# A change to a kernel

A Trainium2 kernel in raw Bass. Each change is traced through the code before it is run; then its result is given, and at the end why.

## The inputs

From the reference program:

~~~python
kernel_name = 'mk_decoder_preln_d1_seqx_r2_2f8133'
~~~

The reference program's inputs, by name, type and shape:

~~~text
x: float32 [32, 256, 512]
ctx_1024: float32 [32, 256, 512]
L0_xattn_w_sim: float32 [1536]
L0_xattn_b_sim: float32 [1]
L0_xattn_W_qv: float32 [2048, 512]
L0_xattn_b_qv: float32 [512]
L0_ffn_W_r: float32 [512, 512]
L0_ffn_W_k: float32 [512, 512]
L0_ffn_W_v: float32 [512, 512]
L0_ffn_mu_r: float32 [512]
L0_ffn_mu_k: float32 [512]
~~~

## The kernel

This version passes the check below. Parts that the changes do not touch are left out, as marked.

~~~python
from contextlib import ExitStack
import concourse.bass as bass
from concourse import mybir
ACT = mybir.ActivationFunctionType
ALU = mybir.AluOpType
AX = mybir.AxisListType
F32 = mybir.dt.float32
F32R = mybir.dt.float32r
P = 128
B, S, D = 32, 256, 512
H = 16
HD = D // H
TT = S // P
C = D // P
G = C
R = H // G
EPS = 1e-5
SCALE = HD ** -0.5
SHIFT = D * SCALE / 2
MERGE_ORDER = [2, 3, 0, 1]
LATE = {"pre": -1, "att": 0, "xa": 1, "ffn": 2}
FILLS = {
    "T0": [("eT0", "xa"), ("yT0", "ffn"), ("sim", "xa"), ("aT", "xa"), ("ub", "xa"),
           ("xT0", "pre")],
    "T1": [("eT1", "xa"), ("pv0", "att"), ("pv1", "att"),
           ("pv2", "att"), ("pv3", "att"), ("xT1", "pre")],
    "D0": [("cT0", "xa"), ("yT1", "ffn"), ("k0", "ffn"), ("r0", "ffn"), ("r1", "ffn"), ("hq0", "xa"), ("h0", "xa")],
    "D1": [("cT1", "xa"), ("k1", "ffn"), ("v0", "ffn"), ("v1", "ffn"), ("hq1", "xa"), ("h1", "xa")],
}
BANK = {name: bank for bank, fills in FILLS.items() for name, _ in fills}
BANKS = list(FILLS)
TMP_USES = [("ew", "xa", "ew", 2, 2), ("xk", "ffn", "xk", 2, 2), ("e_w1", "xa", "e_w1", TT, TT),
            ("xr", "ffn", "xr", 2, 2), ("ka", "ffn", "ka", 2, 2), ("hc", "xa", "hc", C, C), ("eh", "xa", "eh", 2, 2),
            ("weff", "xa", "weff", C, C)]
SETUP_FILLS = {"D0": 6, "D1": 6}
def fill_number(name, i):
    fills = FILLS[BANK[name]]
    at = [f for f, _ in fills].index(name)
    through = [LATE[stage] - (n <= at) for n, (_, stage) in enumerate(fills)]
    if isinstance(i, int):
        return SETUP_FILLS.get(BANK[name], 0) + sum(min(max(i - late, 0), B) for late in through)
    return i * len(fills) + (SETUP_FILLS.get(BANK[name], 0) - sum(through))
def build(nc, x, ctx_in, w_sim, b_sim, w_qv, b_qv, w_r, w_k, w_v, mu_r, mu_k, out):
    with ExitStack() as stack:
        def sb(name, shape, dt=F32):
            return stack.enter_context(nc.sbuf_tensor(name, shape, dt))
        def sem(name):
            return stack.enter_context(nc.semaphore(name))
# ... lines 49 to 67 left out
        x2 = sb("x2", [P, TT, D])
# ... lines 69 to 79 left out
        area_c = sb("area_c", [P, 2 * C * S], F32R)
# ... lines 81 to 84 left out
        def pair(area, n, width, base=0, step=C * S):
            return [area[:, base + h * step:base + h * step + n * width].rearrange("p (c s) -> p c s", c=n)
                    for h in range(2)]
        cT, kaT, ewT, ehT = (pair(t, C, S) for t in (area_c, area_k, area_e, area_e))
# ... lines 89 to 107 left out
        ps = {n: stack.enter_context(nc.psum_tensor(n, [P, D], F32)) for n in BANKS}
        ps_scores = stack.enter_context(nc.psum_tensor("ps_scores", [P, R, D], F32))
        filled = {n: sem(f"filled_{n}") for n in BANKS}
        drained = {n: sem(f"drained_{n}") for n in BANKS}
        x_loaded, ctx_loaded, x1_loaded, out_stored = map(sem, ("x_loaded", "ctx_loaded", "x1_loaded", "out_stored"))
        small_loaded, w_turned, w_split, wqv_loaded = map(sem, ("small_loaded", "w_turned", "w_split", "wqv_loaded"))
        stage_loaded = [sem(f"stage_loaded_{n}") for n in range(4)]
        w_hi, consts_ready, ident_zero = map(sem, ("w_hi", "consts_ready", "ident_zero"))
# ... lines 116 to 123 left out
        eT_hi, eT_split, cT_hi, xT_hi, aT_hi, hqT_hi = map(
            sem, ("eT_hi", "eT_split", "cT_hi", "xT_hi", "aT_hi", "hqT_hi"))
        KINDS = ("ew", "xk", "xr", "ka", "eh", "weff")
# ... lines 127 to 130 left out
        ew_rest_f = sem("ew_rest_f")
        ctx_hi, ctx_split = sem("ctx_hi"), sem("ctx_split")
        pool_passed, dve_passed, sp_passed = map(sem, ("pool_passed", "dve_passed", "sp_passed"))
        out_ready = sem("out_ready")
        neg_max_ready, a_exp, a_rsum_ready, a_normed, e_w1_ready, u_ready = map(
            sem, ("neg_max_ready", "a_exp", "a_rsum_ready", "a_normed", "e_w1_ready", "u_ready"))
        ub_max_ready, batt_ready, ub_rsum_ready, hc_ready = map(
            sem, ("ub_max_ready", "batt_ready", "ub_rsum_ready", "hc_ready"))
        def wait(eng, semaphore, value):
            if not isinstance(value, int) or value > 0:
                eng.wait_ge(semaphore, value)
        def wait_filled(eng, name, i):
            eng.wait_ge(filled[BANK[name]], fill_number(name, i))
        def wait_drained(eng, name, i):
            eng.wait_ge(drained[BANK[name]], fill_number(name, i))
        def stages(i):
            return {n for n, late in LATE.items() if 0 <= i - late < B}
        def wait_tmp(eng, kind, i):
            tmp_used = {**split, "hc": hc_ready, "e_w1": e_w1_ready}
            at = [use[0] for use in TMP_USES].index(kind)
            for n in range(at - 1, at - 1 - len(TMP_USES), -1):
                _, stage_name, count, upto, per = TMP_USES[n]
                j = i - (n < 0)
                if not isinstance(i, int) or stage_name in stages(j):
                    eng.wait_ge(tmp_used[count], per * (j - LATE[stage_name]) + upto)
                    return
        def half(bank_ap):
            return bank_ap.rearrange("p (c s) -> p c s", c=2)
        def steps(eng, step):
            first = max(LATE.values())
            last = B - 1 + min(LATE.values())
            for i in range(min(LATE.values()), first):
                step(i, stages(i))
            with eng.Fori(first, last + 1) as i:
                step(i, set(LATE))
            for i in range(last + 1, B + max(LATE.values())):
                step(i, stages(i))
        stage = [x1b[:], y[:], x2[:], eTf[:].rearrange("p (h c) s -> p h (c s)", h=2)]
        staged = [(n, h) for n in ("wkT", "wrT", "wvT", "wqv2", "wqv3") for h in range(2)]
        turned = ("wkT", "wrT", "wvT")
        def wait_staged(eng, n):
            eng.wait_ge(stage_loaded[n % len(stage)], 16 * (n // len(stage) + 1))
        def wait_stage_free(eng):
            eng.wait_ge(w_turned, len(turned))
            eng.wait_ge(w_split, len(staged) - 2 * len(turned))
        block = stack.enter_context(nc.Block())
        @block.sync
        def _(sp):
            xv = x.rearrange("b (t p) d -> b p t d", p=P)
            cv = ctx_in.rearrange("b (t p) d -> b p t d", p=P)
            ov = out.rearrange("b (t p) d -> b p t d", p=P)
            wqv = w_qv.rearrange("(q h c p) d -> q h p c d", q=4, h=2, p=P)
            dram = {"wkT": w_k, "wrT": w_r, "wvT": w_v}
            def load_staged(n):
                name, h = staged[n]
                if n >= len(stage):
                    sp.wait_ge(w_turned, (n - len(stage)) // 2 + 1)
                src = dram[name].rearrange("(h c p) d -> h p c d", h=2, p=P)[h] if name in turned else \
                    wqv[int(name[-1]) - 1, h]
                sp.dma_start(stage[n % len(stage)], src).then_inc(stage_loaded[n % len(stage)], 16)
            def step(i, on):
                p, n, m, l = i + 1, i, i - 1, i - 2
                if "pre" in on and "xa" not in on:
                    if p:
                        sp.wait_ge(normed["x"], TT * p)
                    sp.dma_start(x_in[:], xv[p]).then_inc(x_loaded, 16)
                if "att" in on:
                    wait(sp, normed["e"], TT * n)
                    wait(sp, x1b_ready, n)
                    sp.dma_start(x1[:], xv[n]).then_inc(x1_loaded, 16)
                if "pre" in on and "xa" in on:
                    wait_filled(sp, "eT1", i)
                    sp.sem_inc(sp_passed, 1)
                    sp.wait_ge(e_w1_ready, TT * (m + 1))
                    sp.dma_start(x_in[:], xv[p]).then_inc(x_loaded, 16)
                if "xa" in on and not (isinstance(m, int) and m == B - 1):
                    sp.wait_ge(ctx_split, m + 1)
                    sp.dma_start(ctx_sb[:], cv[m + 1]).then_inc(ctx_loaded, 16)
                if "ffn" in on:
                    for t in range(TT):
                        sp.wait_ge(out_ready, TT * l + t + 1)
                        sp.dma_start(ov[l][:, t], x2[:, t, :]).then_inc(out_stored, 16)
                if isinstance(i, int) and i == -1:
                    for n in range(len(stage)):
                        load_staged(n)
                    sp.dma_start(ctx_sb[:], cv[0]).then_inc(ctx_loaded, 16)
                if isinstance(i, int) and i == 0:
                    for n in range(len(stage), len(staged)):
                        load_staged(n)
                    for h in range(2):
                        sp.dma_start(wqv1[:, 2 * h:2 * h + 2, :], wqv[0, h]).then_inc(wqv_loaded, 16)
                        sp.dma_start(wqv4[:, 2 * h:2 * h + 2, :], wqv[3, h]).then_inc(wqv_loaded, 16)
            steps(sp, step)
            sp.wait_ge(out_stored, 16 * TT * B)
        @block.gpsimd
        def _(pool):
# ... lines 227 to 247 left out
            def root(n, b):
                pool.wait_ge(var_done[n], b + 1)
                pool.tensor_tensor(rstd[n][:], var[n][:], neg_half[:], ALU.pow).then_inc(rstd_done[n], 1)
            def mask(n, g):
                pool.wait_ge(probs_ready, G * n + g + 1)
                pool.sem_inc(pool_passed, 1)
                for k in range(TT):
                    diag = probs[:, :, 2 * k * P:(2 * k + 1) * P]
                    last = pool.affine_select(out=diag, in_=diag, compare_op=ALU.is_ge, fill=0.0, base=0,
                                              pattern=[[0, R], [1, P]], channel_multiplier=-1)
                last.then_inc(probs_masked, 1)
            def add_out(i, l, t):
                wait_drained(pool, f"v{t}", i)
                pool.tensor_tensor(x2[:, t, :], x2[:, t, :], y[:, t, :], ALU.add).then_inc(out_ready, 1)
            def step(i, on):
                p, n, m, l = i + 1, i, i - 1, i - 2
# ... lines 264 to 267 left out
                if "xa" in on:
# ... lines 269 to 276 left out
                    else:
                        wait_drained(pool, "h0", i - 1)
                        wait_drained(pool, "h1", i - 1)
                    for t in range(TT):
                        last = pool.tensor_tensor(x1b[:, t, :], x1[:, t, :], b_row[:], ALU.add)
                    last.then_inc(x1b_ready, 1)
                if "att" in on:
                    mask(n, 1)
                if "xa" in on:
                    for h in range(2):
                        pool.wait_ge(eT_hi, 2 * m + h + 1)
                        pool.tensor_tensor(eT[1][:, 2 * h:2 * h + 2, :], eTf[:, 2 * h:2 * h + 2, :],
                                           eT[0][:, 2 * h:2 * h + 2, :].bitcast(F32), ALU.subtract)\
                            .then_inc(eT_split, 1)
                    pool.wait_ge(ctx_loaded, 16 * (m + 1))
                    wait_filled(pool, "cT1", i)
                    if "ffn" in on:
                        wait_filled(pool, "k1", i)
                    pool.sem_inc(pool_passed, 1)
                    for t in range(TT):
                        last = pool.tensor_scalar(c_rows[0][:, t, :], ctx_sb[:, t, :], 1.0, 0.0, ALU.mult, ALU.add)
                    last.then_inc(ctx_hi, 1)
                    pool.wait_ge(ctx_hi, m + 1)
                    for t in range(TT):
                        last = pool.tensor_tensor(c_rows[1][:, t, :], ctx_sb[:, t, :],
                                                  c_rows[0][:, t, :].bitcast(F32), ALU.subtract)
                    last.then_inc(ctx_split, 1)
                if "att" in on:
                    mask(n, 2)
                if "pre" in on:
                    root("x", p)
                if "ffn" in on:
                    add_out(i, l, 0)
                if "att" in on:
                    mask(n, 3)
                if "ffn" in on:
                    add_out(i, l, 1)
                if "att" in on:
                    root("e", n)
            steps(pool, step)
        @block.scalar
        def _(act):
            def copy(dst, src):
                return act.activation(dst, src, ACT.Copy)
            def turned_hi(n):
                name = turned[n]
                for kc in range(C):
                    at = C * n + kc
                    bank = f"D{at % 2}"
                    act.wait_ge(filled[bank], at // 2 + 1)
                    act.activation(wT[name][0][:, kc, :], ps[bank][:], ACT.Copy,
                                   scale=0.5 if name == "wvT" else 1.0).then_inc(w_hi, 1)
            def staged_hi():
                for n in range(2 * len(turned), len(staged)):
                    name, h = staged[n]
                    dst = (wqv2 if name == "wqv2" else wqv3)[0]
                    wait_staged(act, n)
                    copy(dst[:, 2 * h:2 * h + 2, :], stage[n % len(stage)]).then_inc(w_hi, 1)
            act.wait_ge(consts_ready, 5)
            act.wait_ge(small_loaded, 7 * 16)
            def exp_scores(n, g):
                act.wait_ge(scores_ready, G * n + g + 1)
                if g:
                    wait_filled(act, f"pv{g - 1}", n)
                elif not isinstance(n, int) or n > 0:
                    wait_filled(act, f"pv{G - 1}", n - 1)
                act.activation(probs[:], ps_scores[:, :, 0:3 * P], ACT.Exp, bias=neg_shift[:], scale=SCALE)\
                    .then_inc(probs_ready, 1)
            def split_hi(kind, dst, b):
                for h in range(2):
                    act.wait_ge(f_ready[kind], 2 * b + h + 1)
                    copy(dst[0][:, 2 * h:2 * h + 2, :], half(tmp[h][:])).then_inc(hi_ready[kind], 1)
            def psum_hi(name, dst, done, i):
                for h in range(2):
                    wait_filled(act, f"{name}{h}", i)
                    copy(dst[0][:, 2 * h:2 * h + 2, :], half(ps[BANK[f"{name}{h}"]][:])).then_inc(done, 1)
            def step(i, on):
                p, n, m, l = i + 1, i, i - 1, i - 2
                def ew_hi(h):
                    copy(ewT[0][:, 2 * h:2 * h + 2, :], half(tmp[h][:])).then_inc(hi_ready["ew"], 1)
                def merged_hi(at):
                    act.wait_ge(f_ready["weff"], C * m + at + 1)
                    copy(weff[MERGE_ORDER[at]][0][:, 0, :], tmp[at % 2][:]).then_inc(hi_ready["weff"], 1)
                def tanh(t):
                    wait_filled(act, f"r{t}", i)
                    act.activation(y[:, t, :], ps[BANK[f"r{t}"]][:], ACT.Tanh, scale=0.5)\
                        .then_inc(drained[BANK[f"r{t}"]], 1)
                if "att" in on:
                    exp_scores(n, 0)
                first_step = isinstance(i, int) and i == 0
                if first_step:
                    turned_hi(0)
                if isinstance(i, int) and i == 1:
                    wait_stage_free(act)
                if "xa" in on:
                    for h in range(2):
                        wait_filled(act, f"eT{h}", i)
                        copy(eTf[:, 2 * h:2 * h + 2, :], half(ps[BANK[f"eT{h}"]][:]))\
                            .then_inc(drained[BANK[f"eT{h}"]], 1)
                if "xa" in on:
                    psum_hi("cT", cT, cT_hi, i)
                    wait_tmp(act, "ew", i)
                    wait_drained(act, "eT0", i)
                    for c in range(2):
                        last = act.activation(half(tmp[0][:])[:, c, :], eTf[:, c, :], ACT.Identity,
                                              bias=w2_col[:, c:c + 1], scale=w3_col[:, c:c + 1])
                    last.then_inc(f_ready["ew"], 1)
                    act.wait_ge(f_ready["ew"], m + 1)
                    ew_hi(0)
                    act.wait_ge(ew_rest_f, m + 1)
                    ew_hi(1)
                if "ffn" in on:
                    for h in range(2):
                        wait_filled(act, f"yT{h}", i)
                        copy(yT[:, 2 * h:2 * h + 2, 1:], half(ps[BANK[f"yT{h}"]][:]))\
                            .then_inc(drained[BANK[f"yT{h}"]], 1)
                if "ffn" in on:
                    split_hi("xk", xkT, l)
                if "att" in on:
                    exp_scores(n, 1)
                if first_step:
                    turned_hi(1)
                if "xa" in on:
                    wait_drained(act, "eT1", i)
                    for h in range(2):
                        copy(eT[0][:, 2 * h:2 * h + 2, :], eTf[:, 2 * h:2 * h + 2, :]).then_inc(eT_hi, 1)
                if "ffn" in on:
                    split_hi("xr", xrT, l)
                if "xa" in on:
                    wait_filled(act, "sim", i)
                    act.wait_ge(neg_max_ready, m + 1)
                    for t in range(TT):
                        last = act.activation(a[:, t, :], ps["T0"][:, t * S:(t + 1) * S], ACT.Exp,
                                              bias=neg_max[:, t:t + 1], accum_out=a_sum[:, t:t + 1])
                        last.then_inc(a_exp if t == 0 else drained[BANK["sim"]], 1)
                if "ffn" in on:
                    for h in range(2):
                        wait_filled(act, f"k{h}", i)
                        act.activation(y[:, h, :], ps[BANK[f"k{h}"]][:], ACT.Relu).then_inc(drained[BANK[f"k{h}"]], 1)
                    split_hi("ka", kaT, l)
                if "att" in on:
                    exp_scores(n, 2)
                if first_step:
                    turned_hi(2)
                if "xa" in on:
                    wait_filled(act, "aT", i)
                    copy(aT[0], half(ps[BANK["aT"]][:])).then_inc(aT_hi, 1)
                if "ffn" in on:
                    tanh(0)
                if "xa" in on:
                    act.wait_ge(ub_max_ready, m + 1)
                    act.activation(batt, ps[BANK["ub"]][:, 0:S], ACT.Exp, bias=ub_neg_max[:],
                                   accum_out=ub_sum[:]).then_inc(drained[BANK["ub"]], 1)
                if "ffn" in on:
                    tanh(1)
                if "att" in on:
                    exp_scores(n, 3)
                if first_step:
# ... lines 435 to 442 left out
                if "pre" in on:
                    for h in range(2):
                        wait_filled(act, f"xT{h}", i)
                        src = half(ps[BANK[f"xT{h}"]][:])
                        copy(xT_late[:, 2 * h:2 * h + 2, :], src[:, :, P:])
                        copy(xT[0][:, 2 * h:2 * h + 2, :], src).then_inc(xT_hi, 1)
            steps(act, step)
        @block.vector
        def _(dve):
            def turned_lo(n):
                name = turned[n]
                for kc in range(C):
                    at = C * n + kc
                    bank = f"D{at % 2}"
                    dve.wait_ge(w_hi, at + 1)
                    dve.scalar_tensor_tensor(wT[name][1][:, kc, :], ps[bank][:], 0.5 if name == "wvT" else 1.0,
                                             wT[name][0][:, kc, :].bitcast(F32), ALU.mult, ALU.subtract)\
                        .then_inc(drained[bank], 1)
            def staged_lo():
                for n in range(2 * len(turned), len(staged)):
                    name, h = staged[n]
                    dst = wqv2 if name == "wqv2" else wqv3
                    dve.wait_ge(w_hi, C * len(turned) + n - 2 * len(turned) + 1)
                    dve.tensor_tensor(dst[1][:, 2 * h:2 * h + 2, :], stage[n % len(stage)],
                                      dst[0][:, 2 * h:2 * h + 2, :].bitcast(F32), ALU.subtract).then_inc(w_split, 1)
            dve.wait_ge(small_loaded, 7 * 16)
            def psum_lo(name, dst, done, per, b, i):
                for h in range(2):
                    bank = BANK[f"{name}{h}"]
                    dve.wait_ge(done, per * b + h + 1)
                    dve.tensor_tensor(dst[1][:, 2 * h:2 * h + 2, :], half(ps[bank][:]),
                                      dst[0][:, 2 * h:2 * h + 2, :].bitcast(F32), ALU.subtract)\
                        .then_inc(drained[bank], 1)
            def split_lo(kind, dst, b):
                for h in range(2):
                    dve.wait_ge(hi_ready[kind], 2 * b + h + 1)
                    dve.tensor_tensor(dst[1][:, 2 * h:2 * h + 2, :], half(tmp[h][:]),
                                      dst[0][:, 2 * h:2 * h + 2, :].bitcast(F32), ALU.subtract)\
                        .then_inc(split[kind], 1)
            def layernorm_stats(n, src, b):
                for t in range(TT):
                    dve.bn_stats(stats[n][:, t, :], src[:, t, :]).then_inc(stats_done[n], 1)
                layernorm_moments(n, b)
            def layernorm_moments(n, b):
                dve.wait_ge(stats_done[n], TT * (b + 1))
                dve.sem_inc(dve_passed, 1)
                for t in range(TT):
                    dve.bn_aggr(moments[n][:, t, :], stats[n][:, t, :]).then_inc(moments_done[n], 1)
                dve.wait_ge(moments_done[n], TT * (b + 1))
                dve.tensor_scalar(var[n][:], moments[n][:, :, 1], EPS, None, ALU.add).then_inc(var_done[n], 1)
            def normalise(n, dst, src, b):
                dve.wait_ge(rstd_done[n], b + 1)
                for t in range(TT):
                    dve.tensor_scalar(dst(t), src(t), moments[n][:, t, 0:1], rstd[n][:, t:t + 1],
                                      ALU.subtract, ALU.mult).then_inc(normed[n], 1)
            def token_steps(b, i):
                wait_filled(dve, "yT1", i)
                for h in range(2):
                    wait_drained(dve, f"yT{h}", i)
                    dve.tensor_tensor(half(y[:, h, :]), yT[:, 2 * h:2 * h + 2, 1:], yT[:, 2 * h:2 * h + 2, 0:S],
                                      ALU.subtract).then_inc(steps_ready, 1)
            def mix(kind, b):
                for h in range(2):
                    dve.wait_ge(steps_ready, 2 * b + h + 1)
                    for c in range(2 * h, 2 * h + 2):
                        last = dve.scalar_tensor_tensor(half(tmp[h][:])[:, c % 2, :], half(y[:, h, :])[:, c % 2, :],
                                                        mu[kind][:, c:c + 1], yT[:, c, 0:S], ALU.mult, ALU.add)
                    last.then_inc(f_ready[kind], 1)
            def scale_values(n, g):
                wait_filled(dve, f"pv{g}", n)
                o = ps["T1"][:].rearrange("p (t r d) -> p t r d", t=TT, r=R)
                dve.reciprocal(r_den[:, g, :, :], o[:, :, :, HD]).then_inc(den_ready, 1)
                wait(dve, x1_ready, G * n + g)
                dve.wait_ge(den_ready, G * n + g + 1)
                dve.tensor_tensor(pv_scaled[:], o[:, :, :, 0:HD],
                                  r_den[:, g, :, :].unsqueeze(3).to_broadcast([P, TT, R, HD]), ALU.mult)\
                    .then_inc(drained[BANK[f"pv{g}"]], 1)
            def add_values(n, g):
                wait_drained(dve, f"pv{g}", n)
                if g == 0:
                    dve.wait_ge(x1_loaded, 16 * (n + 1))
                part = x1[:, :, g * P:(g + 1) * P].rearrange("p t (r d) -> p t r d", r=R)
                dve.tensor_tensor(part, part, pv_scaled[:], ALU.add).then_inc(x1_ready, 1)
            def attend(n, g):
                scale_values(n, g)
                add_values(n, g)
            def step(i, on):
                p, n, m, l = i + 1, i, i - 1, i - 2
                def gate(t):
                    wait_filled(dve, f"v{t}", i)
                    wait_drained(dve, f"r{t}", i)
                    dve.scalar_tensor_tensor(y[:, t, :], y[:, t, :], 1.0, ps[BANK[f"v{t}"]][:], ALU.add, ALU.mult)\
                        .then_inc(drained[BANK[f"v{t}"]], 1)
                def merge(at):
                    c = MERGE_ORDER[at]
                    dve.scalar_tensor_tensor(tmp[at % 2][:], wqv4[:, c, :], hc[:, c:c + 1], wqv1[:, c, :],
                                             ALU.mult, ALU.add).then_inc(f_ready["weff"], 1)
                def merged_lo(at):
                    dst = weff[MERGE_ORDER[at]]
                    dve.wait_ge(hi_ready["weff"], C * m + at + 1)
                    dve.tensor_tensor(dst[1][:, 0, :], tmp[at % 2][:], dst[0][:, 0, :].bitcast(F32),
                                      ALU.subtract).then_inc(split["weff"], 1)
                if "xa" in on:
                    wait_tmp(dve, "ew", i)
                    wait_drained(dve, "eT1", i)
                    for c in range(2, C):
                        last = dve.tensor_scalar(half(tmp[1][:])[:, c % 2, :], eTf[:, c, :], w3_col[:, c:c + 1],
                                                 w2_col[:, c:c + 1], ALU.mult, ALU.add)
                    last.then_inc(ew_rest_f, 1)
                if "ffn" in on:
                    wait(dve, out_ready, TT * l)
                    normalise("y", lambda t: y[:, t, :], lambda t: x2[:, t, :], l)
                if "xa" in on:
                    psum_lo("cT", cT, cT_hi, 2, m, i)
                if "ffn" in on:
                    token_steps(l, i)
                if "ffn" in on:
                    wait_tmp(dve, "xk", i)
                    mix("xk", l)
                    split_lo("xk", xkT, l)
                first_step = isinstance(i, int) and i == 0
                if isinstance(i, int) and i == 1:
                    wait_stage_free(dve)
                    dve.wait_ge(wqv_loaded, 4 * 16)
                if first_step:
                    turned_lo(0)
                if "att" in on:
                    scale_values(n, 0)
                if "xa" in on:
                    wait_tmp(dve, "e_w1", i)
                    dve.wait_ge(normed["e"], TT * (m + 1))
                    for t in range(TT):
                        dve.tensor_tensor_reduce(tmp[t][:], e[:, t, :], w1_row[:], 1.0, b_sim_col[:], ALU.mult,
                                                 ALU.add, e_w1[:, t:t + 1]).then_inc(e_w1_ready, 1)
                    wait_filled(dve, "sim", i)
                    dve.tensor_reduce(neg_max[:], half(ps["T0"][:]), AX.X, ALU.max, negate=True)\
                        .then_inc(neg_max_ready, 1)
                if "att" in on:
                    add_values(n, 0)
                if first_step:
                    turned_lo(1)
                if "ffn" in on:
                    wait_tmp(dve, "xr", i)
                    mix("xr", l)
                if "ffn" in on:
                    split_lo("xr", xrT, l)
                if "xa" in on:
                    wait_drained(dve, "sim", i)
                    dve.reciprocal(a_rsum[:], a_sum[:]).then_inc(a_rsum_ready, 1)
                    dve.wait_ge(e_w1_ready, TT * (m + 1))
# ... lines 593 to 596 left out
                            .then_inc(a_normed, 1)
                if "ffn" in on:
                    wait_tmp(dve, "ka", i)
                    for h in range(2):
                        wait_drained(dve, f"k{h}", i)
                        dve.tensor_tensor(tmp[h][:], y[:, h, :], y[:, h, :], ALU.mult).then_inc(f_ready["ka"], 1)
                    split_lo("ka", kaT, l)
                if "att" in on:
                    attend(n, 1)
                if first_step:
                    turned_lo(2)
                if "pre" in on:
                    dve.wait_ge(x_loaded, 16 * (p + 1))
                    layernorm_stats("x", x_in, p)
                if "xa" in on:
                    dve.wait_ge(aT_hi, m + 1)
                    dve.tensor_tensor(aT[1], half(ps[BANK["aT"]][:]), aT[0].bitcast(F32), ALU.subtract)\
                        .then_inc(drained[BANK["aT"]], 1)
                if "ffn" in on:
                    gate(0)
                if "xa" in on:
                    wait_filled(dve, "ub", i)
                    dve.tensor_reduce(ub_neg_max[:], ps[BANK["ub"]][:, 0:S], AX.X, ALU.max, negate=True)\
                        .then_inc(ub_max_ready, 1)
                if "att" in on:
# ... lines 622 to 633 left out
                if "xa" in on:
                    wait_tmp(dve, "eh", i)
                    for h in range(2):
# ... lines 637 to 640 left out
                        dve.tensor_tensor(tmp[h][:], ps[bank][:], eTf[:, 2 * h:2 * h + 2, :].rearrange(
                            "p c s -> p (c s)"), ALU.mult).then_inc(drained[bank], 1)
                    split_lo("eh", ehT, m)
                if first_step:
# ... lines 645 to 664 left out
                def add_features(t):
                    wait_filled(dve, f"h{t}", i)
                    dve.tensor_tensor(x2[:, t, :], ps[BANK[f"h{t}"]][:], x1b[:, t, :], ALU.add)\
                        .then_inc(drained[BANK[f"h{t}"]], 1)
                def stats_y(t):
                    wait_drained(dve, f"h{t}", i)
                    dve.bn_stats(stats["y"][:, t, :], x2[:, t, :]).then_inc(stats_done["y"], 1)
                if "xa" in on:
                    wait(dve, out_stored, 16 * TT * m)
                    dve.wait_ge(x1b_ready, m + 1)
                    add_features(0)
# ... lines 676 to 688 left out
        def _(pe):
            def transpose(dst, src, n=P):
                return pe.transpose(dst, src, ident[:])
            def product(dst, lhs, rhs, start, stop):
                return list(passes(dst, lhs, rhs, start, stop))[-1]
            def passes(dst, lhs, rhs, start, stop):
                for n, (x, w) in enumerate(((0, 0), (0, 1), (1, 0))):
                    yield pe.matmul(dst, lhs[x], rhs[w], start=start and n == 0, stop=stop and n == 2)
            def claim(name, i):
                pe.wait_ge(drained[BANK[name]], fill_number(name, i) - 1)
                return ps[BANK[name]]
            def parts(pair, *index):
                return [t[index] for t in pair]
            ALL = slice(None)
            pe.wait_ge(consts_ready, 5)
            def turn_weights(n):
                wait_staged(pe, 2 * n)
                wait_staged(pe, 2 * n + 1)
                for kc in range(C):
                    at = C * n + kc
                    bank = f"D{at % 2}"
                    wait(pe, drained[bank], at // 2)
                    for dc in range(C):
                        src = stage[(2 * n + dc // 2) % len(stage)][:, dc % 2, kc * P:(kc + 1) * P]
                        last = transpose(ps[bank][:, dc * P:(dc + 1) * P], src)
                    last.then_inc(filled[bank], 1)
                pe.wait_ge(filled[bank], at // 2 + 1)
                pe.sem_inc(w_turned, 1)
            def turn(name, src, i):
                for h in range(2):
                    dst = claim(f"{name}{h}", i)
                    for c in range(2 * h, 2 * h + 2):
                        for t in range(TT):
                            at = (c % 2) * S + t * P
                            last = transpose(dst[:, at:at + P], src(t, c))
                    last.then_inc(filled[BANK[f"{name}{h}"]], 1)
            def score_passes(n, g):
                if g:
                    pe.wait_ge(probs_ready, G * n + g)
                else:
                    wait(pe, probs_ready, G * n)
                for nth, (lhs, rhs) in enumerate(((0, 0), (0, 1), (1, 0))):
                    for r in range(R):
# ... lines 732 to 741 left out
            def head(k, h):
                v = xn[:, k, h * HD:(h + 1) * HD]
                return bass.AP(tensor=v.tensor, offset=v.offset, ap=[list(v.ap[0]), [D - h * HD, 2], [1, HD]])
            def value_blocks(n, g):
                name = f"pv{g}"
                dst = claim(name, n)
                pe.wait_ge(probs_masked, G * n + g + 1)
                for t in range(TT):
                    for r in range(R):
                        at = (t * R + r) * 2 * HD
                        for k in range(t + 1):
                            cols = slice((k + t) * P, (k + t + 1) * P)
                            last = pe.matmul(dst[:, at:at + 2 * HD], probs[:, r, cols], head(k, g * R + r),
                                             start=k == 0, stop=k == t)
                            if (t, r, k) == (TT - 1, R - 1, t):
                                last.then_inc(filled[BANK[name]], 1)
                            yield
            def go_on(work, count):
                for _ in range(count):
                    next(work, None)
            def finish(work):
                for _ in work:
                    pass
            NOTHING = iter(())
            def tokens_by(name, dst, x, w, t, start=True, stop=True, beside=NOTHING, count=0):
                for c in range(C):
                    for nth, last in enumerate(passes(dst[:], parts(x, ALL, c, slice(t * P, (t + 1) * P)), w(c),
                                                      start and c == 0, stop and c == C - 1)):
                        if stop and (c, nth) == (C - 1, 2):
                            last.then_inc(filled[BANK[name]], 1)
                        go_on(beside, count)
            def step(i, on):
                p, n, m, l = i + 1, i, i - 1, i - 2
                def weighted(name, source, weights, t, beside=NOTHING, count=0):
                    name = f"{name}{t}"
                    tokens_by(name, claim(name, i), source, lambda c: parts(wT[weights], ALL, c, ALL), t,
                              beside=beside, count=count)
                def features(t, lhs, rhs, start, stop, beside=NOTHING, count=0):
                    name = f"h{t}"
                    tokens_by(name, ps[BANK[name]], lhs, rhs, t, start, stop, beside, count)
                if "xa" in on:
                    pe.wait_ge(normed["e"], TT * (m + 1))
                    turn("eT", lambda t, c: e[:, t, c * P:(c + 1) * P], i)
                    pe.wait_ge(ctx_loaded, 16 * (m + 1))
                    turn("cT", lambda t, c: ctx_sb[:, t, c * P:(c + 1) * P], i)
                if "att" in on:
                    finish(score_passes(n, 1))
                if "ffn" in on:
                    pe.wait_ge(normed["y"], TT * (l + 1))
                    turn("yT", lambda t, c: y[:, t, c * P:(c + 1) * P], i)
                first_step = isinstance(i, int) and i == 0
                if first_step:
                    turn_weights(0)
                if "att" in on:
                    finish(value_blocks(n, 0))
                if first_step:
                    turn_weights(1)
                if "xa" in on:
                    pe.wait_ge(split["ew"], 2 * (m + 1))
                    wait_drained(pe, "cT1", i)
                    dst = claim("sim", i)
                    for t in range(TT):
                        for c in range(C):
                            last = product(dst[:, t * S:(t + 1) * S], parts(ewT, ALL, c, slice(t * P, (t + 1) * P)),
                                           parts(cT, ALL, c, ALL), c == 0, c == C - 1)
                    last.then_inc(filled[BANK["sim"]], 1)
                values1 = value_blocks(n, 1) if "att" in on else NOTHING
                if "ffn" in on:
                    pe.wait_ge(split["xk"], 2 * (l + 1))
                    for h in range(2):
                        dst = claim(f"k{h}", i)
                        for d in range(2 * h, 2 * h + 2):
                            for c in range(C):
                                for nth, last in enumerate(passes(dst[:, (d % 2) * S:(d % 2 + 1) * S],
                                                                  parts(wT["wkT"], ALL, c, slice(d * P, (d + 1) * P)),
                                                                  parts(xkT, ALL, c, ALL), c == 0, c == C - 1)):
                                    if (d, c, nth) == (2 * h + 1, C - 1, 2):
                                        last.then_inc(filled[BANK[f"k{h}"]], 1)
                                    if h and nth % 2 == 0:
                                        go_on(values1, 1)
# ... lines 822 to 829 left out
                if "xa" in on:
                    pe.wait_ge(a_normed, TT * (m + 1))
                    dst = claim("aT", i)
                    for j in range(TT):
                        for t in range(TT):
                            last = transpose(dst[:, j * S + t * P:j * S + (t + 1) * P], a[:, t, j * P:(j + 1) * P])
                    last.then_inc(filled[BANK["aT"]], 1)
                if "ffn" in on:
                    pe.wait_ge(split["ka"], 2 * (l + 1))
                    weighted("v", kaT, "wvT", 0)
                if "xa" in on:
                    pe.wait_ge(u_ready, m + 1)
                    dst = claim("ub", i)
                    for t in range(TT):
                        last = pe.matmul(dst[:, t * P:(t + 1) * P], u[:, t:t + 1].to_broadcast([P, P]), ident[:],
                                         start=True, stop=True)
                    last.then_inc(filled[BANK["ub"]], 1)
                if first_step:
                    turn_weights(2)
                values2 = value_blocks(n, 2) if "att" in on else NOTHING
                if "ffn" in on:
                    weighted("r", xrT, "wrT", 1, values2, 1)
                scores3 = score_passes(n, 3) if "att" in on else NOTHING
                if "ffn" not in on:
                    finish(scores3)
                finish(values2)
                if "ffn" in on:
                    weighted("v", kaT, "wvT", 1, scores3, 2)
                finish(scores3)
                if "xa" in on:
                    pe.wait_ge(ctx_split, m + 1)
                    wait_drained(pe, "aT", i)
                    for h in range(2):
                        dst = claim(f"hq{h}", i)
                        for c in range(2 * h, 2 * h + 2):
                            for j in range(TT):
                                last = product(dst[:, (c % 2) * S:(c % 2 + 1) * S],
                                               parts(c_rows, ALL, j, slice(c * P, (c + 1) * P)),
                                               parts(aT, ALL, j, ALL), j == 0, j == TT - 1)
                        last.then_inc(filled[BANK[f"hq{h}"]], 1)
                if "att" in on:
                    finish(value_blocks(n, 3))
                if "xa" in on:
                    wait_drained(pe, "hq0", i)
                    wait_drained(pe, "hq1", i)
                    for t in range(TT):
                        features(t, hqT, lambda c: parts(wqv2, ALL, c, ALL), True, False)
# ... lines 877 to 895 left out
_INS = ["x", "ctx_1024", "L0_xattn_w_sim", "L0_xattn_b_sim", "L0_xattn_W_qv", "L0_xattn_b_qv", "L0_ffn_W_r",
        "L0_ffn_W_k", "L0_ffn_W_v", "L0_ffn_mu_r", "L0_ffn_mu_k"]
def kernel(**inputs):
    import numpy as np
    import concourse.bacc as bacc
    from concourse.bass_utils import run_bass_kernel_spmd as run
    nc = bacc.Bacc("TRN2", target_bir_lowering=False, num_devices=1)
    arrays, args = {}, []
    for name in _INS:
        arrays[f"in_{name}"] = np.ascontiguousarray(inputs[name])
        args.append(nc.dram_tensor(f"in_{name}", arrays[f"in_{name}"].shape, F32, kind="ExternalInput").ap())
    args.append(nc.dram_tensor("out", (B, S, D), F32, kind="ExternalOutput").ap())
    build(nc, *args)
    return run(nc, [arrays], core_ids=[0]).results[0]["out"]
~~~

## The check

Each version is built for the chip and then run in the instruction-level simulator with its race detector on. The run must end, and the outputs must be finite and agree with the reference within bounds. A version can fail by a data race, a semaphore race, a deadlock, NaN or inf, wrong values, a read of memory that it has not written, or a refusal by the build. The simulator fills memory that was never written with NaN and refuses most reads of bytes that still belong to an earlier tile. The race detector takes semaphore waits and drains, with what follows from them, as order. Queue order serves between TensorE's matmuls and transposes, except in the row-tile case below; on another engine it does not order a compute instruction's write after an earlier compute instruction's read, whatever the distance. It also counts as data races, when nothing orders them, two engines on one PSUM bank and 32-partition quadrant, reads included; two matmuls from different row tiles of one tiling mode into one bank and quadrant; and two Pool instructions in which different Q7 cores both read or both write the same 16 partitions, the cores being counted from each operand's start partition. A wait on an engine's compute instruction covers its earlier compute instructions. Most reads of SBUF or PSUM bytes last written under another tensor's name are refused, padding included.

## Change 1, to the kernel above

~~~diff
--- before.py
+++ after.py
@@ -22,10 +22,10 @@
 FILLS = {
     "T0": [("eT0", "xa"), ("yT0", "ffn"), ("sim", "xa"), ("aT", "xa"), ("ub", "xa"),
            ("xT0", "pre")],
-    "T1": [("eT1", "xa"), ("pv0", "att"), ("pv1", "att"),
+    "T1": [("eT1", "xa"), ("yT1", "ffn"), ("pv1", "att"),
            ("pv2", "att"), ("pv3", "att"), ("xT1", "pre")],
-    "D0": [("cT0", "xa"), ("yT1", "ffn"), ("k0", "ffn"), ("r0", "ffn"), ("r1", "ffn"), ("hq0", "xa"), ("h0", "xa")],
-    "D1": [("cT1", "xa"), ("k1", "ffn"), ("v0", "ffn"), ("v1", "ffn"), ("hq1", "xa"), ("h1", "xa")],
+    "D0": [("cT0", "xa"), ("k0", "ffn"), ("r0", "ffn"), ("r1", "ffn"), ("hq0", "xa"), ("h0", "xa")],
+    "D1": [("cT1", "xa"), ("pv0", "att"), ("k1", "ffn"), ("v0", "ffn"), ("v1", "ffn"), ("hq1", "xa"), ("h1", "xa")],
 }
 BANK = {name: bank for bank, fills in FILLS.items() for name, _ in fills}
 BANKS = list(FILLS)
@@ -318,12 +318,10 @@
         def _(act):
             def copy(dst, src):
                 return act.activation(dst, src, ACT.Copy)
-            def turned_hi(n):
-                name = turned[n]
-                for kc in range(C):
-                    at = C * n + kc
-                    bank = f"D{at % 2}"
-                    act.wait_ge(filled[bank], at // 2 + 1)
+            def turned_hi():
+                for n in range(len(turned) * C):
+                    name, kc, bank = turned[n // C], n % C, f"D{n % 2}"
+                    act.wait_ge(filled[bank], n // 2 + 1)
                     act.activation(wT[name][0][:, kc, :], ps[bank][:], ACT.Copy,
                                    scale=0.5 if name == "wvT" else 1.0).then_inc(w_hi, 1)
             def staged_hi():
@@ -365,7 +363,7 @@
                     exp_scores(n, 0)
                 first_step = isinstance(i, int) and i == 0
                 if first_step:
-                    turned_hi(0)
+                    turned_hi()
                 if isinstance(i, int) and i == 1:
                     wait_stage_free(act)
                 if "xa" in on:
@@ -383,19 +381,18 @@
                     last.then_inc(f_ready["ew"], 1)
                     act.wait_ge(f_ready["ew"], m + 1)
                     ew_hi(0)
-                    act.wait_ge(ew_rest_f, m + 1)
-                    ew_hi(1)
                 if "ffn" in on:
                     for h in range(2):
                         wait_filled(act, f"yT{h}", i)
                         copy(yT[:, 2 * h:2 * h + 2, 1:], half(ps[BANK[f"yT{h}"]][:]))\
                             .then_inc(drained[BANK[f"yT{h}"]], 1)
+                if "xa" in on:
+                    act.wait_ge(ew_rest_f, m + 1)
+                    ew_hi(1)
                 if "ffn" in on:
                     split_hi("xk", xkT, l)
                 if "att" in on:
                     exp_scores(n, 1)
-                if first_step:
-                    turned_hi(1)
                 if "xa" in on:
                     wait_drained(act, "eT1", i)
                     for h in range(2):
@@ -416,8 +413,6 @@
                     split_hi("ka", kaT, l)
                 if "att" in on:
                     exp_scores(n, 2)
-                if first_step:
-                    turned_hi(2)
                 if "xa" in on:
                     wait_filled(act, "aT", i)
                     copy(aT[0], half(ps[BANK["aT"]][:])).then_inc(aT_hi, 1)
@@ -449,12 +444,10 @@
             steps(act, step)
         @block.vector
         def _(dve):
-            def turned_lo(n):
-                name = turned[n]
-                for kc in range(C):
-                    at = C * n + kc
-                    bank = f"D{at % 2}"
-                    dve.wait_ge(w_hi, at + 1)
+            def turned_lo():
+                for n in range(len(turned) * C):
+                    name, kc, bank = turned[n // C], n % C, f"D{n % 2}"
+                    dve.wait_ge(w_hi, n + 1)
                     dve.scalar_tensor_tensor(wT[name][1][:, kc, :], ps[bank][:], 0.5 if name == "wvT" else 1.0,
                                              wT[name][0][:, kc, :].bitcast(F32), ALU.mult, ALU.subtract)\
                         .then_inc(drained[bank], 1)
@@ -466,8 +459,8 @@
                     dve.tensor_tensor(dst[1][:, 2 * h:2 * h + 2, :], stage[n % len(stage)],
                                       dst[0][:, 2 * h:2 * h + 2, :].bitcast(F32), ALU.subtract).then_inc(w_split, 1)
             dve.wait_ge(small_loaded, 7 * 16)
-            def psum_lo(name, dst, done, per, b, i):
-                for h in range(2):
+            def psum_lo(name, dst, done, per, b, i, halves=range(2)):
+                for h in halves:
                     bank = BANK[f"{name}{h}"]
                     dve.wait_ge(done, per * b + h + 1)
                     dve.tensor_tensor(dst[1][:, 2 * h:2 * h + 2, :], half(ps[bank][:]),
@@ -510,7 +503,7 @@
                     last.then_inc(f_ready[kind], 1)
             def scale_values(n, g):
                 wait_filled(dve, f"pv{g}", n)
-                o = ps["T1"][:].rearrange("p (t r d) -> p t r d", t=TT, r=R)
+                o = ps[BANK[f"pv{g}"]][:].rearrange("p (t r d) -> p t r d", t=TT, r=R)
                 dve.reciprocal(r_den[:, g, :, :], o[:, :, :, HD]).then_inc(den_ready, 1)
                 wait(dve, x1_ready, G * n + g)
                 dve.wait_ge(den_ready, G * n + g + 1)
@@ -542,18 +535,18 @@
                     dve.wait_ge(hi_ready["weff"], C * m + at + 1)
                     dve.tensor_tensor(dst[1][:, 0, :], tmp[at % 2][:], dst[0][:, 0, :].bitcast(F32),
                                       ALU.subtract).then_inc(split["weff"], 1)
-                if "xa" in on:
+                if "ffn" in on:
+                    wait(dve, out_ready, TT * l)
+                    normalise("y", lambda t: y[:, t, :], lambda t: x2[:, t, :], l)
+                if "xa" in on:
+                    psum_lo("cT", cT, cT_hi, 2, m, i, [1])
                     wait_tmp(dve, "ew", i)
                     wait_drained(dve, "eT1", i)
                     for c in range(2, C):
                         last = dve.tensor_scalar(half(tmp[1][:])[:, c % 2, :], eTf[:, c, :], w3_col[:, c:c + 1],
                                                  w2_col[:, c:c + 1], ALU.mult, ALU.add)
                     last.then_inc(ew_rest_f, 1)
-                if "ffn" in on:
-                    wait(dve, out_ready, TT * l)
-                    normalise("y", lambda t: y[:, t, :], lambda t: x2[:, t, :], l)
-                if "xa" in on:
-                    psum_lo("cT", cT, cT_hi, 2, m, i)
+                    psum_lo("cT", cT, cT_hi, 2, m, i, [0])
                 if "ffn" in on:
                     token_steps(l, i)
                 if "ffn" in on:
@@ -565,7 +558,7 @@
                     wait_stage_free(dve)
                     dve.wait_ge(wqv_loaded, 4 * 16)
                 if first_step:
-                    turned_lo(0)
+                    turned_lo()
                 if "att" in on:
                     scale_values(n, 0)
                 if "xa" in on:
@@ -579,8 +572,6 @@
                         .then_inc(neg_max_ready, 1)
                 if "att" in on:
                     add_values(n, 0)
-                if first_step:
-                    turned_lo(1)
                 if "ffn" in on:
                     wait_tmp(dve, "xr", i)
                     mix("xr", l)
@@ -603,8 +594,6 @@
                     split_lo("ka", kaT, l)
                 if "att" in on:
                     attend(n, 1)
-                if first_step:
-                    turned_lo(2)
                 if "pre" in on:
                     dve.wait_ge(x_loaded, 16 * (p + 1))
                     layernorm_stats("x", x_in, p)
@@ -701,19 +690,20 @@
                 return [t[index] for t in pair]
             ALL = slice(None)
             pe.wait_ge(consts_ready, 5)
-            def turn_weights(n):
-                wait_staged(pe, 2 * n)
-                wait_staged(pe, 2 * n + 1)
-                for kc in range(C):
-                    at = C * n + kc
-                    bank = f"D{at % 2}"
-                    wait(pe, drained[bank], at // 2)
+            def turn_weights():
+                for n in range(len(turned) * C):
+                    matrix, kc, bank = n // C, n % C, f"D{n % 2}"
+                    if kc == 0:
+                        wait_staged(pe, 2 * matrix)
+                        wait_staged(pe, 2 * matrix + 1)
+                    wait(pe, drained[bank], n // 2)
                     for dc in range(C):
-                        src = stage[(2 * n + dc // 2) % len(stage)][:, dc % 2, kc * P:(kc + 1) * P]
+                        src = stage[(2 * matrix + dc // 2) % len(stage)][:, dc % 2, kc * P:(kc + 1) * P]
                         last = transpose(ps[bank][:, dc * P:(dc + 1) * P], src)
                     last.then_inc(filled[bank], 1)
-                pe.wait_ge(filled[bank], at // 2 + 1)
-                pe.sem_inc(w_turned, 1)
+                    if kc == C - 1:
+                        pe.wait_ge(filled[bank], n // 2 + 1)
+                        pe.sem_inc(w_turned, 1)
             def turn(name, src, i):
                 for h in range(2):
                     dst = claim(f"{name}{h}", i)
@@ -791,11 +781,9 @@
                     turn("yT", lambda t, c: y[:, t, c * P:(c + 1) * P], i)
                 first_step = isinstance(i, int) and i == 0
                 if first_step:
-                    turn_weights(0)
+                    turn_weights()
                 if "att" in on:
                     finish(value_blocks(n, 0))
-                if first_step:
-                    turn_weights(1)
                 if "xa" in on:
                     pe.wait_ge(split["ew"], 2 * (m + 1))
                     wait_drained(pe, "cT1", i)
@@ -844,8 +832,6 @@
                         last = pe.matmul(dst[:, t * P:(t + 1) * P], u[:, t:t + 1].to_broadcast([P, P]), ident[:],
                                          start=True, stop=True)
                     last.then_inc(filled[BANK["ub"]], 1)
-                if first_step:
-                    turn_weights(2)
                 values2 = value_blocks(n, 2) if "att" in on else NOTHING
                 if "ffn" in on:
                     weighted("r", xrT, "wrT", 1, values2, 1)
~~~

### Trace

**Step 1: the hunks, in order.**
- FILLS: `yT1` moves from D0 to T1 and `pv0` from T1 to D1, so every fill number of T1, D0 and D1 changes.
- ACT `turned_hi()`, DVE `turned_lo()` and PE `turn_weights()` now run all 12 weight transposes in one go at step 0 (stage slots, `filled`/`drained` of D0 and D1, `w_hi`, `w_turned`).
- ACT: `ew_hi(1)` moves behind the `yT` copies (`ew_rest_f`, `tmp[1]`).
- DVE: `psum_lo` gains `halves`; `scale_values` reads `ps[BANK[f"pv{g}"]]`.
- DVE step start: `normalise("y")` goes first, then `psum_lo` of `cT` half 1, the `ew` rest, then `psum_lo` of half 0.

**Step 2: do the new fill lists match PE's issue order?**
In a full step the printed PE order gives these sequences:
- T1: eT1, yT1, pv1, pv2, pv3; the `xT1` call is in the left-out lines 877 to 895, so its place is not checked.
- D1: cT1, pv0, k1, v0, v1, hq1, h1.
- D0: cT0, k0, then r1, hq0, h0.

The `r0` call is in the left-out lines 822 to 829, so its place is not checked.

At i=0, `fill_number("pv0", 0)` is 6 + (cT1: 0) + (pv0: 1) + 0 = 7. The claim therefore waits for `drained[D1]` >= 6, which is exactly the six setup drains.

In the loop i runs from 2 to 30. At i=2 the `ffn` terms are 0 or 1, and at i=30 the `pre` term is at most 32 = B, so nothing needs clipping. `exp_scores(n, 0)` at i=2 uses `n - 1` = 1; `yT1` then contributes 1 - 1 = 0. Those numbers hold.

**Step 3: can the merged setup deadlock?**
At step 0 PE runs `score_passes(n, 1)`, which needs `probs_ready` 1. ACT gives that from `exp_scores(n, 0)`, ahead of `turned_hi()`. `score_passes` is partly left out; its opening wait is printed.

Then for n = 0..11 PE waits for `drained[bank]` >= n // 2, ACT waits for `filled[bank]` >= n // 2 + 1, and DVE waits for `w_hi` >= n + 1. Each waits on earlier work only.

At n=8 PE waits for stage slots 0 and 1 at 32. SP loads items 4 and 5 after `w_turned` >= 1, which PE raised after n=3. SP's earlier wait at step 0, `normed["x"]` >= 2, belongs to step -1, whose normalising lines are left out. `pe.wait_ge(filled[bank], n // 2 + 1)` precedes each `sem_inc`, so a reload follows PE's reads. No cycle appears in the printed lines.

**Step 4: does the new steady order deadlock?**
PE needs `normed["y"]` for `yT`; DVE now does that first. `yT1` claims T1 after ACT's `eT1` copy, which comes early on ACT. `pv0` claims D1 after DVE's `psum_lo` of half 1, and that needs only `cT_hi` from ACT's `psum_hi`. ACT's `ew_hi(1)` now waits behind `yT1`, which PE fills before `sim`. DVE's `scale_values(n, 0)` waits for `pv0`, which PE issues before `k1`, and `k1` claims D1 after that drain. The chain runs forward.

**Step 5: is the moved `pv0` read the right bank?**
`scale_values` now uses `ps[BANK["pv0"]]`, which is D1, written by `value_blocks` through `claim`. Shape and dtype are unchanged, and the `wait_filled` precedes it. `k1` cannot overwrite until the multiply has raised `drained[D1]`. That closes it.

**Step 6: does anything rely on `cT` half 0 being finished before half 1?**
Formerly `psum_lo("cT", cT, cT_hi, 2, m, i)` ran h=0, then h=1. A wait on the half-1 drain covered both, since a wait on an engine's compute instruction covers its earlier compute instructions.

The DVE order is now: half 1 (`drained[D1]`), `tensor_scalar` into `tmp[1]` (`ew_rest_f`), half 0 (`drained[D0]`).

The consumer on PE is unchanged:
`pe.wait_ge(split["ew"], 2 * (m + 1))`, `wait_drained(pe, "cT1", i)`, `dst = claim("sim", i)`.

It then runs `product(..., parts(cT, ALL, c, ALL), ...)`. `passes` includes the pair (0, 1), which reads `cT[1]`; for c = 0 and 1 that is `cT[1][:, 0:2, :]`, the output of half 0.

At i=1, m=0: `fill_number("cT1", 1)` is 6 + 1 (cT1) + 1 (pv0 of step 0) = 8. DVE reaches it with half 1 alone. The half-0 write raises `drained[D0]` to 7, and `sim` does not wait for that.

**Step 7: does another path order the half-0 write before `sim`?**
- `split["ew"]`: DVE's printed lines up to its wait for `sim` hold no ew split, and a split after that wait would come too late for `sim`. The split itself is in left-out lines. It needs the ACT high part from `ew_hi(1)`, whose DVE dependence is `ew_rest_f`. That increment is on the `tensor_scalar` before the half-0 subtraction, so it says nothing about it.
- `claim("sim")` waits for T0's previous fill: `yT0`, or `eT0` at i=1. ACT raises both.
- `claim("pv0")` waits for the `cT1` count of D1 again.
- `probs_masked` comes from Pool after ACT's `exp_scores(n, 0)`, and ACT issues that before even `psum_hi("cT")`. Pool's lines 264 to 267 and 269 to 276 are left out; nothing printed suggests a wait there on D0.
- `claim("k0")` would wait for `cT0` on D0, but PE issues `k0` after `sim`, and at i=1 there is no `ffn` work.

DVE sums such as `steps_ready` and `f_ready["xk"]` come after half 0, yet no printed wait of PE ahead of `sim` depends on them. The read and the write of `cT[1][:, 0:2, :]` are left unordered.

**Step 8: would timing or queue order hide it?**
Half 0 follows the `ew` rest closely, so in time it probably lands before ACT and the split let `sim` start. The values may well be right. But the Trainium skill's architecture overview says the engines run in parallel and synchronise only through semaphores, so DVE issue position gives PE nothing. The detector counts order from waits, and none covers this pair.

**Step 9: the remaining moved pieces.**
`token_steps` waits for `yT1` filled before overwriting `y`; PE issued `yT0` earlier, so its reads are covered. Semaphore increments on D1 alternate between DVE (`pv0`) and ACT (`k1`), chained by PE's claims. `eT1`'s drain is still waited for before `eTf` is read. These close.

**Step 10: weighing.**
One fault stands: from i=1 on, PE's `sim` matmuls read `cT[1]` half 0 with only the half-1 drain awaited, after the two halves swapped order. It is missing order on every schedule, while the setup and bank moves hold. The doubt is a hidden wait in the left-out Pool lines. The forecast is a data race between DVE's write and PE's read in SBUF.

Verdict before the run: it fails with a data race (chance of passing: 10 in 100).

### Result

The version failed with a data race.

~~~text
RaceCondition: Single-core race (core 0)
READ(area_c) without proper synchronization with prior op WRITE(area_c) which is DVE instruction #57, but this READ is only synchronized with DVE instructions through #56.
Prior Instruction I-974 : DVE TensorTensor wait:S[cT_hi]>=1 out=[dt.float32r@area_c_set+1024:[[2048, 128], [1, 512]]] in=[dt.float32@D0_set:[[512, 128], [1, 512]], dt.float32@area_c_set:[[2048, 128], [1, 512]]] op=AluOpType.subtract  update:S[drained_D0]++1
Current Instruction I-2004 :  PE Matmult out=[dt.float32@T0_set:[[512, 128], [1, 256]]] in=[dt.float32r@area_c_set+1024:[[2048, 128], [1, 256]], dt.float32r@area_e_set:[[2048, 128], [1, 128]]] start_tensor_calc=False stop_tensor_calc=False tile_size=(128, 128) tile_position=(0, 0) 
~~~

## Trying a fix

Step 7 found this fault. I-974 is the half-0 `psum_lo`, DVE instruction #57, writing `cT[1]` at `area_c` offset 1024; I-2004 is the `sim` matmul, covered only through #56. PE must await `drained[D0]` for `cT0`, now DVE's last `cT` write.

~~~diff
--- before.py
+++ after.py
@@ -787,5 +787,5 @@
                 if "xa" in on:
                     pe.wait_ge(split["ew"], 2 * (m + 1))
-                    wait_drained(pe, "cT1", i)
+                    wait_drained(pe, "cT0", i)
                     dst = claim("sim", i)
                     for t in range(TT):
~~~

The half-0 subtraction follows half 1 on DVE, so its drain covers both writes before `sim`. At i=1 the count on D0 is 6 + 1 = 7. DVE reaches it without needing `sim`, and `k0` is claimed only later, so neither a cycle nor a semaphore race appears. What remains is a second fault in the moved setup or in left-out lines, such as the ew split; the printed waits suggest none. Chance of passing: 89 in 100.

The patched version passed the check.

The run confirms the missing wait and, in the simulator, the merged setup and the bank moves; the patched version was not run on a chip. The patch cures the fault. It drops the separate wait on D1, which DVE's order makes needless, since half 1 comes first. `sim` can no longer overlap the half-0 subtraction, but it reads that output, so no order is added beyond need.

## Why change 1 failed

The deciding rule is the check's: semaphore waits make order, and a wait on an engine's compute instruction covers its earlier compute instructions, not its later ones. The Trainium skill's architecture overview agrees that engines run in parallel and synchronise only through semaphores. Before the change, half 0 preceded half 1 on DVE, so the single `cT1` wait protected both. On a chip nothing orders this read after the write, so stale low parts could enter `sim`; how often is not run.

The trace in hindsight. Steps 6 and 7 decided it, and they hold. The recount of 8 for `cT1` at i=1 holds (6 + 1 + 1), as does 7 on D0. Step 1 goes too far in saying that every fill number of T1, D0 and D1 changes: the count for `cT0` at i=1 is 7 under both lists, and the one for `xT1` at i=-1 is 1 under both. The forecast does not rest on that. The order of the ew split and Pool's waits rested on left-out lines; the message settles that no hidden wait covers the pair. Steps 3 and 4, no deadlock, rested partly on left-out lines as well; the patched version's pass supports them, since its one line touches neither the merged setup nor the order in which DVE and PE issue their work.

To carry over. When a change reorders or splits instructions on one engine, list each wait on another engine that names one of them, and check that every earlier read or write which the wait was needed to cover still precedes the named instruction, or is ordered by another wait or by what follows from one.
